# A change to a kernel

A Trainium2 kernel in Tile. Each change is traced through the code before it is run; then its result is given, and at the end why.

## The kernel

This version passes the check below. Parts that the changes do not touch are left out, as marked.

~~~python
from contextlib import ExitStack
import concourse.bass as bass
import concourse.tile as tile
from concourse import mybir
from concourse.masks import make_identity
from concourse._compat import with_exitstack
F32 = mybir.dt.float32
BF16 = mybir.dt.bfloat16
AF = mybir.ActivationFunctionType
ALU = mybir.AluOpType
PSUM = bass.MemoryType.PSUM
P = 128
GC = 2
GT = GC * P
D = 512
KD = D // P
E = 1024
KE = E // P
FF = 2048
KF = FF // P
TAPS = 4
HIST = TAPS - 1
# ... lines 23 to 27 left out
class Mixer:
    def __init__(self, name, heads, state, c_at, mup_z, mup_conv, eps, norm_after_gate):
        self.name = name
        self.heads = heads
        self.head = E // heads
        self.state = state
        self.mup_z = mup_z
        self.mup_conv = mup_conv
        self.eps = eps
        self.norm_after_gate = norm_after_gate
        self.conv = E + 2 * state
        self.tiles = self.conv // P
        self.z0 = 0
        self.h0 = E
        self.bc0 = 2 * E
        self.dt0 = E + self.conv
        self.cols = self.dt0 + heads
        self.c_tile, self.c_part = c_at
MIX_A = Mixer("a", 16, 64, (KE, 64), 1.0, 1.0, 1e-6, True)
MIX_B = Mixer("b", 64, 128, (KE + 1, 0), 0.25, 0.5, 1e-5, False)
# ... lines 48 to 81 left out
    gate_b,
    out_gamma,
    out_beta,
    out,
):
    nc = tc.nc
    NB, S, _ = x.shape
    NCH = S // P
    NT = NB * NCH
    const = ctx.enter_context(tc.tile_pool(name="const", bufs=1))
    xp = ctx.enter_context(tc.tile_pool(name="xp", bufs=6, reuse_waits="tile"))
    dr = ctx.enter_context(tc.tile_pool(name="dr", bufs=1, space=bass.MemoryType.DRAM))
    wts = ctx.enter_context(tc.tile_pool(name="wts", bufs=1))
    x_rows = x.rearrange("b (c p) d -> (b c) p d", p=P)
    out_rows = out.rearrange("b (c p) d -> (b c) p d", p=P)
    streams = [[x_rows[i] for i in range(NT)]]
    for part in ("a", "fa", "b"):
        streams.append([dr.tile([P, D], F32, tag=f"x{part}{i}", name=f"x{part}{i}") for i in range(NT)])
# ... lines 100 to 106 stand in the diff
        v = src.rearrange("(k p) n -> p k n", p=P)
        for i, (k0, k1, n0, n1) in enumerate(parts):
            eng = nc.sync if i % 2 == 0 else nc.gpsimd
            eng.dma_start(t[:, k0:k1, n0:n1], v[:, k0:k1, n0:n1])
        return t
    first_x = [load_x(x_rows, i, f"x_first{i}") for i in range(GC)]
    ident = const.tile([P, P], F32, tag="ident", name="ident")
    make_identity(nc, ident)
    ones = const.tile([P, P], F32, tag="ones", name="ones")
    nc.vector.memset(ones, 1.0)
    le = const.tile([P, P], F32, tag="le", name="le")
    nc.gpsimd.affine_select(
        out=le, in_=ones, compare_op=ALU.is_ge, fill=0.0, base=0, pattern=[[1, P]], channel_multiplier=-1
    )
    gt = const.tile([P, P], F32, tag="gt", name="gt")
    nc.gpsimd.affine_select(
        out=gt, in_=ones, compare_op=ALU.is_gt, fill=0.0, base=0, pattern=[[-1, P]], channel_multiplier=1
    )
    later = const.tile([P, P], BF16, tag="later", name="later")
    nc.vector.tensor_scalar(later, le, 1.0, -MASKED, ALU.subtract, ALU.mult)
    ident16 = const.tile([P, P], BF16, tag="ident16", name="ident16")
    nc.vector.tensor_copy(ident16, ident)
    neg_half = const.tile([P, 1], F32, tag="neg_half", name="neg_half")
    nc.vector.memset(neg_half, -0.5)
    def rsqrt(v):
        nc.gpsimd.tensor_tensor(v, v, neg_half[: v.shape[0]], ALU.pow)
    def layer_stats(pool, src, eps, tag, name, bufs=None):
        n = src.shape[0]
        st = pool.tile([P, 6], F32, tag=f"st_{tag}", name=f"st_{name}")
        nc.vector.bn_stats(st[:n], src)
        mv = pool.tile([P, 2], F32, tag=f"mv_{tag}", name=f"mv_{name}", bufs=bufs)
        nc.vector.bn_aggr(mv[:n], st[:n])
        nc.vector.tensor_scalar_add(mv[:n, 1:2], mv[:n, 1:2], eps)
        rsqrt(mv[:n, 1:2])
        return mv[:n]
    def normalize(dst, src, mv):
        nc.vector.tensor_scalar(dst, src, mv[:, 0:1], mv[:, 1:2], ALU.subtract, ALU.mult)
    def mixer(m, in_w, conv_w, conv_b, dt_bias, A_log, Dv, norm_w, out_w, src, dst, first):
        NH, HD, N = m.heads, m.head, m.state
        HB = 4
        HT = P // HD
        HALF = NH // 2
        CT = max(HD, 32)
        CG = P // CT
        HC = CT // HD
# ... lines 152 to 158 stand in the diff
            sm = stack.enter_context(tc.tile_pool(name=f"sm_{m.name}", bufs=2, reuse_waits="tile"))
            p_mm = stack.enter_context(tc.tile_pool(name=f"mm_{m.name}", bufs=3, space=PSUM))
            p_seg = stack.enter_context(tc.tile_pool(name=f"seg_{m.name}", bufs=1, space=PSUM))
            p_y = stack.enter_context(tc.tile_pool(name=f"y_{m.name}", bufs=1, space=PSUM))
            dram = stack.enter_context(tc.tile_pool(name=f"cs_{m.name}", bufs=2, space=bass.MemoryType.DRAM))
            def mm(name):
                return p_mm.tile([P, 512], F32, tag="mm", name=name)
            cuts = [(m.bc0, m.cols), (m.h0, m.h0 + 512), (m.h0 + 512, m.bc0), (m.z0, 512), (512, m.h0)]
            w_in = load_big(
                "w1", [P, KD, m.cols], in_w, f"w_in_{m.name}", [(0, KD, n0, n1) for n0, n1 in cuts]
            )
            cw = wk.tile([P, m.tiles, TAPS], F32, tag="cw", name=f"cw_{m.name}")
            nc.sync.dma_start(cw, conv_w)
            cb = wk.tile([P, m.tiles], F32, tag="cb", name=f"cb_{m.name}")
            nc.sync.dma_start(cb, conv_b)
            nw = wk.tile([P, KE], F32, tag="nw", name=f"nw_{m.name}")
            nc.sync.dma_start(nw, norm_w)
            dtb = wk.tile([P, NH], F32, tag="dtb", name=f"dtb_{m.name}")
            nc.sync.dma_start(dtb, dt_bias.partition_broadcast(P))
            Ab = wk.tile([P, NH], F32, tag="Ab", name=f"Ab_{m.name}")
            nc.sync.dma_start(Ab, A_log.partition_broadcast(P))
            Dc = wk.tile([P, KE], F32, tag="Dc", name=f"Dc_{m.name}")
            d_heads = Dv.rearrange("(e h) -> h e", h=HT)
            for h in range(HT):
                nc.sync.dma_start(
                    Dc[h * HD : (h + 1) * HD, :], d_heads[h : h + 1, :].to_broadcast([HD, KE])
                )
            w_out = load_big("w2", [P, KE, D], out_w, f"w_out_{m.name}", [(0, KE, 0, D)])
            nc.vector.tensor_scalar_mul(cw, cw, 0.5 * m.mup_conv)
            nc.vector.tensor_scalar_mul(cb, cb, 0.5)
            nc.vector.tensor_scalar_min(Ab, Ab, A_LOG_MAX)
            nc.scalar.activation(Ab, Ab, AF.Exp)
            nc.vector.tensor_scalar_mul(Ab, Ab, -A_SCALE)
            for e in range(KE):
                nc.vector.tensor_scalar_mul(w_out[:, e, :], w_out[:, e, :], nw[:, e : e + 1])
            hdts = [
                wk.tile([P, NH // HC, HW, HD], F32, tag=f"hdt{i}", name=f"hdt_{m.name}_{i}") for i in range(2)
            ]
            if HC > 1:
                for t in hdts:
                    nc.gpsimd.memset(t, 0.0)
            eye = ident.rearrange("p (r w) -> p r w", w=32)
            flags = wk.tile([P, TS + HB + 1], F32, tag="flags", name=f"flags_{m.name}")
            for i, at in enumerate([slice(t, t + 17, 16) for t in [*range(TS), *range(4, 4 + HB)]] + [slice(8, 9)]):
                nc.vector.tensor_reduce(flags[:, i : i + 1], eye[:, :, at], mybir.AxisListType.XY, ALU.add)
            pick, heads4, row8 = flags[:, :TS], flags[:, TS : TS + HB], flags[:, TS + HB :]
            pasts, sums = [], []
            for i in range(2):
                past = wk.tile([P, TS, P], F32, tag=f"past{i}", name=f"past_{m.name}_{i}")
                nc.vector.tensor_scalar_mul(past, pick.unsqueeze(2).to_broadcast([P, TS, P]), -1.0)
                nc.vector.tensor_scalar(past[:, :, 64:], past[:, :, 64:], row8, None, ALU.add)
                upto = wk.tile([P, HB, P], F32, tag=f"upto{i}", name=f"upto_{m.name}_{i}")
                nc.vector.tensor_copy(upto, heads4.unsqueeze(2).to_broadcast([P, HB, P]))
                nc.vector.scalar_tensor_tensor(
                    upto[:, :, :64], row8.unsqueeze(1).to_broadcast([P, HB, 64]), MASKED, upto[:, :, :64], ALU.mult, ALU.add
# ... lines 214 to 239 stand in the diff
                    for k in range(KD):
                        nc.tensor.matmul(
                            pd[:, :NH],
                            xnT[:, k, HIST + c * P : HIST + (c + 1) * P],
                            w_in[:, k, m.dt0 : m.dt0 + NH],
                            start=(k == 0),
# ... lines 246 to 275 stand in the diff
                        pcs[: 2 * HP, c * P : (c + 1) * P],
                        parts[:, c, :, :].rearrange("p i h -> p (i h)"),
                        le,
# ... lines 279 to 332 stand in the diff
                            nc.tensor.matmul(
                                pz[:, q * GT : (q + 1) * GT],
                                w_in[:, k, m.z0 + e * P : m.z0 + (e + 1) * P],
                                xnT[:, k, HIST:],
# ... lines 337 to 361 stand in the diff
                    for q in range(4):
                        nc.tensor.transpose(tp[:, q * P : (q + 1) * P], hs[half * 2 + q // 2][:, q % 2, cols], ident)
                    n = slice(half * HALF // HC, (half + 1) * HALF // HC)
# ... lines 365 to 371 stand in the diff
                    )
                    for r in range(2 * half, 2 * half + 2):
                        nc.gpsimd.tensor_mul(
                            hs[r][:, :, cols],
# ... lines 376 to 408 stand in the diff
                        for q in range(2):
                            at = slice(64 * q, 64 * q + 64)
                            nc.tensor.matmul(
                                sg_ps[at, r, :, at],
                                ident16[at, at],
                                later[at, at].unsqueeze(1).to_broadcast([64, HB, 64]),
                                start=True,
                                stop=False,
                                skip_group_check=True,
                            )
                    for r in range(4):
                        rows = slice(32 * r, 32 * r + 24)
                        nc.tensor.matmul(
                            sg_ps[:, r], past[rows, t, :], upto[rows], start=False, stop=True, skip_group_check=True
                        )
                    Ls = []
# ... lines 425 to 480 stand in the diff
                        sr = sq[:, 2 * r : 2 * r + 2, :]
                        if not m.norm_after_gate:
                            nc.scalar.activation(sr, yh, AF.Square)
                        nc.gpsimd.tensor_mul(yh, yh, zs[half * 2 + r][:, :, cols])
# ... lines 485 to 505 stand in the diff
                        nc.tensor.matmul(pst[:N, :], Bt, hdr[:, hsl], start=True, stop=True)
                        if begin:
# ... lines 508 to 539 stand in the diff
        stack = ExitStack()
        with stack:
            wk = stack.enter_context(tc.tile_pool(name=f"wk_f{r}", bufs=1, reuse_waits="tile"))
            sm = stack.enter_context(tc.tile_pool(name=f"sm_f{r}", bufs=4, reuse_waits="tile"))
            p_tp = stack.enter_context(tc.tile_pool(name=f"tp_f{r}", bufs=2, space=PSUM))
            p_g = stack.enter_context(tc.tile_pool(name=f"g_f{r}", bufs=2, space=PSUM))
            p_t = stack.enter_context(tc.tile_pool(name=f"t_f{r}", bufs=2, space=PSUM))
            p_c = stack.enter_context(tc.tile_pool(name=f"c_f{r}", bufs=2, space=PSUM))
            def row(src, tag, parts=P):
                t = wk.tile([parts, D], F32, tag=tag, name=f"{tag}_{r}")
                nc.gpsimd.dma_start(t, src.partition_broadcast(parts))
                return t
            def col(src, tag, n):
                t = wk.tile([P, n], F32, tag=tag, name=f"{tag}_{r}")
                nc.sync.dma_start(t, src)
                return t
            gw = wk.tile([P, KD, D], F32, tag="gw", name=f"gw_{r}")
            nc.gpsimd.dma_start(gw, gate_w.rearrange("(k p) n -> p k n", p=P))
            gb = row(gate_b, "gb")
            ing, inb = col(in_gamma, "ing", KD), col(in_beta, "inb", KD)
            agb, d2b = row(agg_b, "agb", NB), row(d2_b, "d2b", NB)
            png, pnb = col(pn_gamma, "png", KD), col(pn_beta, "pnb", KD)
            d1b = col(d1_b, "d1b", KF)
            w_agg = wk.tile([P, KD, D], F32, tag="aggbc", name=f"agg_{r}")
            nc.sync.dma_start(w_agg, agg_w.rearrange("(k p) n -> p k n", p=P))
            w_d1 = load_big("w1", [P, KD, FF], d1_w, f"d1_{r}", [(0, KD, q * D, (q + 1) * D) for q in range(FF // D)])
            d2_rows = d2_w.rearrange("(s r) n -> s r n", s=2)
            w_d2 = [load_big("w2", [P, KF // 2, D], d2_rows[0], f"d2a_{r}", [(0, KE, 0, D)])]
            t = wk.tile([P, KF // 2, D], F32, tag="d2b_w", name=f"d2b_w_{r}")
            nc.gpsimd.dma_start(t, d2_rows[1].rearrange("(k p) n -> p k n", p=P))
            w_d2.append(t)
            gam, bet, bcb = row(out_gamma, "gam"), row(out_beta, "bet"), row(bc_b, "bcb")
            def spread(ap):
                return ap.unsqueeze(2).to_broadcast([P, ap.shape[1], NB])
            def zero_columns(tag, n):
                t = wk.tile([P, n, 32], F32, tag=tag, name=f"{tag}_{r}")
                nc.gpsimd.memset(t, 0.0)
                return t
            tnT = zero_columns("tnT", KD)
            hT = zero_columns("hT", KF)
            sums = wk.tile([P, NB], F32, tag="sums", name=f"sums_{r}")
            nc.vector.tensor_copy(sums, ident[:, 0:NB])
            for g in range(1, CG):
                nc.vector.tensor_add(sums, sums, ident[:, 32 * g : 32 * g + NB])
            def to_columns(src, n, name):
                tp = p_c.tile([P, 512], F32, tag="c", name=name)
                for k in range(n):
                    nc.tensor.transpose(
                        tp[:, k * NB : (k + 1) * NB], src[:, k * P : (k + 1) * P], ident[:NB, :NB]
                    )
                return tp[:, : n * NB].rearrange("p (k b) -> p k b", k=n)
            def bank(name):
                return p_t.tile([P, D], F32, tag="t", name=name)
            def split_project(src, weight, name):
                ps = bank(name)
                n = len(weight)
                for k in range(n // CG):
                    for g in range(CG):
# ... lines 598 to 605 left out
                rows = wk.tile([P, D], F32, tag="rows", name=f"rows_{name}", bufs=2)
                nc.scalar.copy(rows, ps)
                ps = bank(f"sum_{name}")
# ... lines 609 to 618 left out
            th = wk.tile([NB, D], F32, tag="thought", name=f"thought_{r}")
# ... lines 620 to 622 left out
            for s in range(4):
# ... lines 624 to 628 left out
                ps = bank(f"d1_ps_{tag}")
# ... lines 630 to 638 left out
                hr = wk.tile([P, D], F32, tag="rows", name=f"hr_{tag}", bufs=2)
                nc.scalar.copy(hr, ps)
                tp = p_c.tile([P, 512], F32, tag="c", name=f"tph_{tag}")
# ... lines 642 to 645 left out
                bias = d1b.rearrange("p (g k) -> p k g", g=CG).unsqueeze(3).to_broadcast([P, KD, CG, NB])
# ... lines 647 to 650 left out
                ps = split_project(hT, [w_d2[k // KE][:, k % KE, :] for k in range(KF)], f"d2_ps_{tag}")
                nc.vector.tensor_add(th, th, ps)
            gated = []
            for i in range(NT):
                tag = f"{r}_{i}"
                xi = load_x(src, i, f"x_f{tag}")
                mv = layer_stats(sm, xi, 1e-5, "g", f"g{tag}", bufs=NT)
                nb = sm.tile([P, 1], F32, tag="nb", name=f"nb_{tag}", bufs=NT)
                nc.vector.scalar_tensor_tensor(nb, mv[:, 0:1], -1.0, mv[:, 1:2], ALU.mult, ALU.mult)
                xn = wk.tile([P, D], F32, tag="xn", name=f"xn_f{tag}", bufs=3)
                nc.scalar.activation(xn, xi, AF.Identity, bias=nb, scale=mv[:, 1:2])
                tp = p_tp.tile([P, 512], F32, tag="tp", name=f"tpg_{tag}")
                for k in range(KD):
                    nc.tensor.transpose(tp[:, k * P : (k + 1) * P], xn[:, k * P : (k + 1) * P], ident)
                xnT = wk.tile([P, KD, P], F32, tag="xnT", name=f"xnT_f{tag}", bufs=2)
                nc.scalar.copy(xnT.rearrange("p k t -> p (k t)"), tp)
                ps = p_g.tile([P, 512], F32, tag="g", name=f"g_ps_{tag}")
# ... lines 668 to 679 left out
            for b in range(NB):
                rep = wk.tile([P, KD, P], F32, tag="xnT", name=f"rep_{r}_{b}", bufs=2)
                nc.vector.tensor_copy(rep, thT[:, :, b : b + 1].to_broadcast([P, KD, P]))
                ps = bank(f"bc_ps_{r}_{b}")
# ... lines 684 to 688 left out
            for i in range(NT):
                tag = f"{r}_{i}"
                sg, nb, mv = gated[i]
                xi = load_x(src, i, f"x_g{tag}")
                nc.vector.scalar_tensor_tensor(sg, sg, 1.0, hbc[i // NCH], ALU.add, ALU.mult)
                o = wk.tile([P, D], F32, tag="xn", name=f"o_{tag}", bufs=3)
# ... lines 695 to 745 left out
def kernel(**inputs):
# ... lines 747 to 751 left out
    for name, lay in _INS:
# ... lines 753 to 755 left out
        args.append(nc.dram_tensor(f"in_{name}", a.shape, mybir.dt.from_np(a.dtype), kind="ExternalInput").ap())
    shape = inputs[_A + "x"].shape
    args.append(nc.dram_tensor("out_0", shape, F32, kind="ExternalOutput").ap())
# ... lines 759 to 762 left out
~~~

## The check

Each version is built for the chip and then run in the instruction-level simulator with its race detector on. The run must end, and the outputs must be finite and agree with the reference within bounds. A version can fail by a data race, a semaphore race, a deadlock, NaN or inf, wrong values, a read of memory that it has not written, or a refusal by the build. The simulator fills memory that was never written with NaN and refuses most reads of bytes that still belong to an earlier tile. Tile gives a tile its slot at its first write; tiles of one tag take their slots in the order in which the code first writes them, while other ready work may be reordered; a deadlock over slots is found when the kernel is built.

## Change 1, to the kernel above

~~~diff
--- before.py
+++ after.py
@@ -100,7 +100,7 @@
     streams.append([out_rows[i] for i in range(NT)])
     def load_x(src, i, name):
         t = xp.tile([P, D], F32, tag="x", name=name)
-        (nc.sync if i % 2 == 0 else nc.gpsimd).dma_start(t, src[i])
+        nc.sync.dma_start(t, src[i])
         return t
     def load_big(tag, shape, src, name, parts):
         t = wts.tile(shape, F32, tag=tag, name=name)
@@ -152,7 +152,8 @@
         HW = 2 * HC - 1
         TS = NH // 16
         HP = max(NH, 32)
-        LB = 3
+        LB = 4
+        FILL = 1.0
         stack = ExitStack()
         with stack:
             wk = stack.enter_context(tc.tile_pool(name=f"wk_{m.name}", bufs=1, reuse_waits="tile"))
@@ -214,26 +215,80 @@
                 )
                 pasts.append(past)
                 sums.append(upto)
-            def front(b, g, prev_xnT):
-                tag = f"{m.name}_{b}_{g}"
-                xnT = wk.tile([P, KD, HIST + GT], F32, tag="xnT", name=f"xnT_{tag}", bufs=2)
-                if g == 0:
+            gc = 0.5 * m.mup_z
+            class Group:
+                def __init__(self, b, g):
+                    self.b, self.g = b, g
+                    self.tag = f"{m.name}_{b}_{g}"
+                    self.xs = []
+                    for c in range(GC):
+                        i = b * NCH + g * GC + c
+                        self.xs.append(first[i] if i < len(first) else load_x(src, i, f"x_{self.tag}_{c}"))
+            def front(f, prev):
+                tag = f.tag
+                xnT = f.xnT = wk.tile([P, KD, HIST + GT], F32, tag="xnT", name=f"xnT_{tag}", bufs=2)
+                if prev is None:
                     nc.gpsimd.memset(xnT[:, :, 0:HIST], 0.0)
                 else:
-                    nc.gpsimd.tensor_copy(xnT[:, :, 0:HIST], prev_xnT[:, :, GT : GT + HIST])
-                xs = []
+                    nc.gpsimd.tensor_copy(xnT[:, :, 0:HIST], prev.xnT[:, :, GT : GT + HIST])
+                mv = sm.tile([P, GC, 2], F32, tag="mv_x", name=f"mv_{tag}")
                 for c in range(GC):
-                    i = b * NCH + g * GC + c
-                    xs.append(first[i] if i < len(first) else load_x(src, i, f"x_{tag}_{c}"))
-                    mv = layer_stats(sm, xs[c], 1e-5, "x", f"{tag}_{c}")
-                    xn = wk.tile([P, D], F32, tag="xn", name=f"xn_{tag}_{c}")
-                    normalize(xn, xs[c], mv)
+                    st = sm.tile([P, 6], F32, tag="st_x", name=f"st_{tag}_{c}")
+                    nc.vector.bn_stats(st, f.xs[c])
+                    nc.vector.bn_aggr(mv[:, c, :], st)
+                    nc.vector.tensor_scalar_add(mv[:, c, 1:2], mv[:, c, 1:2], 1e-5)
+                    rsqrt(mv[:, c, 1:2])
+                yield 0.0
+                xns = []
+                for c in range(GC):
+                    xn = wk.tile([P, D], F32, tag="xn", name=f"xn_{tag}_{c}", bufs=2)
+                    normalize(xn, f.xs[c], mv[:, c, :])
+                    xns.append(xn)
+                yield 0.0
+                for c in range(GC):
                     tp = mm(f"tpx_{tag}_{c}")
                     for k in range(KD):
-                        nc.tensor.transpose(tp[:, k * P : (k + 1) * P], xn[:, k * P : (k + 1) * P], ident)
+                        nc.tensor.transpose(tp[:, k * P : (k + 1) * P], xns[c][:, k * P : (k + 1) * P], ident)
                     nc.scalar.copy(
                         xnT[:, :, HIST + c * P : HIST + (c + 1) * P], tp.rearrange("p (k t) -> p k t", k=KD)
                     )
+                yield 0.9
+                f.Bc = wk.tile([N, GT], F32, tag="Bc", name=f"Bc_{tag}", bufs=2)
+                f.Cc = wk.tile([N, GT], F32, tag="Cc", name=f"Cc_{tag}", bufs=2)
+                f.hs = []
+                us = {}
+                def convolve(j):
+                    ps = mm(f"pc_{tag}_{j}")
+                    for k in range(KD):
+                        nc.tensor.matmul(
+                            ps[:, : HIST + GT],
+                            w_in[:, k, m.h0 + j * P : m.h0 + (j + 1) * P],
+                            xnT[:, k, :],
+                            start=(k == 0),
+                            stop=(k == KD - 1),
+                        )
+                    u = us[j] = wk.tile([P, GT], F32, tag="u", name=f"u_{tag}_{j}", bufs=3)
+                    nc.scalar.activation(
+                        u, ps[:, 0:GT], AF.Identity, bias=cb[:, j : j + 1], scale=cw[:, j, 0:1]
+                    )
+                    for k in range(1, TAPS):
+                        nc.vector.scalar_tensor_tensor(
+                            u, ps[:, k : k + GT], cw[:, j, k : k + 1], u, ALU.mult, ALU.add
+                        )
+                def silu(j):
+                    u = us.pop(j)
+                    th = wk.tile([P, GT], F32, tag="th", name=f"th_{tag}_{j}", bufs=2)
+                    nc.scalar.activation(th, u, AF.Tanh)
+                    if j >= KE:
+                        if j == KE:
+                            nc.vector.scalar_tensor_tensor(f.Bc, th[:N], 1.0, u[:N], ALU.add, ALU.mult)
+                        if j == m.c_tile:
+                            q = slice(m.c_part, m.c_part + N)
+                            nc.vector.scalar_tensor_tensor(f.Cc, th[q], 1.0, u[q], ALU.add, ALU.mult)
+                        return
+                    if j % 2 == 0:
+                        f.hs.append(wk.tile([P, 2, GT], F32, tag="h", name=f"h_{tag}_{j}", bufs=8))
+                    nc.vector.scalar_tensor_tensor(f.hs[-1][:, j % 2, :], th, 1.0, u, ALU.add, ALU.mult)
                 v = sm.tile([P, GC, NH], F32, tag="v", name=f"v_{tag}", bufs=1)
                 for c in range(GC):
                     pd = mm(f"pd_{tag}_{c}")
@@ -246,30 +301,41 @@
                             stop=(k == KD - 1),
                         )
                     nc.vector.tensor_add(v[:, c, :], pd[:, :NH], dtb)
-                dt = sm.tile([P, GC, NH], F32, tag="dt", name=f"dt_{tag}")
+                dt = f.dt = sm.tile([P, GC, NH], F32, tag="dt", name=f"dt_{tag}")
                 nc.vector.tensor_scalar_max(dt, v, 0.0)
                 nc.vector.scalar_tensor_tensor(v, dt, -2.0, v, ALU.mult, ALU.add)
-                exu = wk.tile([P, 512], F32, tag="t2k", name=f"exu_{tag}", bufs=3)
+                exu = wk.tile([P, 512], F32, tag="t2k", name=f"exu_{tag}", bufs=4)
                 ex, u1 = (exu[:, i * GC * NH : (i + 1) * GC * NH].rearrange("p (c h) -> p c h", c=GC) for i in (0, 1))
                 nc.scalar.activation(ex, v, AF.Exp)
+                yield 2.4
+                order = [*range(KE, m.tiles), *range(KE)]
+                convolve(order[0])
                 nc.vector.tensor_scalar_add(u1, ex, 1.0)
                 nc.scalar.activation(v, u1, AF.Ln)
+                yield 1.9
+                silu(order[0])
+                convolve(order[1])
                 nc.vector.tensor_add(dt, dt, v)
                 nc.vector.tensor_scalar_add(v, u1, -1.0)
                 nc.vector.tensor_sub(ex, ex, v)
                 nc.vector.reciprocal(u1, u1)
                 nc.vector.tensor_mul(ex, ex, u1)
                 nc.vector.tensor_add(dt, dt, ex)
-                a = sm.tile([P, GC, NH], F32, tag="a", name=f"a_{tag}")
+                a = f.a = sm.tile([P, GC, NH], F32, tag="a", name=f"a_{tag}")
                 nc.vector.tensor_mul(a, dt, Ab.unsqueeze(1).to_broadcast([P, GC, NH]))
                 nc.vector.tensor_scalar(a, a, A_MIN * A_SCALE, 1.0 / A_SCALE, ALU.max, ALU.mult)
-                parts = wk.tile([P, 512], F32, tag="t2k", name=f"parts_{tag}", bufs=3)
+                parts = wk.tile([P, 512], F32, tag="t2k", name=f"parts_{tag}", bufs=4)
                 parts = parts[:, : GC * 2 * HP].rearrange("p (c i h) -> p c i h", c=GC, i=2)
                 if HP > NH:
                     nc.gpsimd.memset(parts, 0.0)
                 hi, lo = parts[:, :, 0, :NH], parts[:, :, 1, :NH]
                 nc.vector.tensor_scalar(hi, a, A_ROUND, A_ROUND, ALU.add, ALU.subtract)
                 nc.vector.tensor_sub(lo, a, hi)
+                yield 1.9
+                silu(order[1])
+                convolve(order[2])
+                yield 1.9
+                silu(order[2])
                 pcs = mm(f"pcs_{tag}")
                 for c in range(GC):
                     nc.tensor.matmul(
@@ -279,54 +345,24 @@
                         start=True,
                         stop=True,
                     )
-                ncs = wk.tile([P, 512], F32, tag="t2k", name=f"ncs_{tag}", bufs=3)
+                ncs = wk.tile([P, 512], F32, tag="t2k", name=f"ncs_{tag}", bufs=4)
                 ncs = ncs[:, :GT].rearrange("p (c l) -> p c l", c=GC)
                 nc.scalar.mul(
                     ncs[: 2 * HP], pcs[: 2 * HP, :GT].rearrange("p (c l) -> p c l", c=GC), -1.0
                 )
-                cs = dram.tile([2, NH, GC, P], F32, tag="cs", name=f"csd_{tag}")
+                f.cs = dram.tile([2, NH, GC, P], F32, tag="cs", name=f"csd_{tag}")
                 for i in range(2):
-                    nc.sync.dma_start(cs[i], ncs[i * HP : i * HP + NH])
-                Bc = wk.tile([N, GT], F32, tag="Bc", name=f"Bc_{tag}", bufs=2)
-                Cc = wk.tile([N, GT], F32, tag="Cc", name=f"Cc_{tag}", bufs=2)
-                hs = []
-                for j in [*range(KE, m.tiles), *range(KE)]:
-                    ps = mm(f"pc_{tag}_{j}")
-                    for k in range(KD):
-                        nc.tensor.matmul(
-                            ps[:, : HIST + GT],
-                            w_in[:, k, m.h0 + j * P : m.h0 + (j + 1) * P],
-                            xnT[:, k, :],
-                            start=(k == 0),
-                            stop=(k == KD - 1),
-                        )
-                    u = wk.tile([P, GT], F32, tag="u", name=f"u_{tag}_{j}", bufs=2)
-                    nc.scalar.activation(
-                        u, ps[:, 0:GT], AF.Identity, bias=cb[:, j : j + 1], scale=cw[:, j, 0:1]
-                    )
-                    for k in range(1, TAPS):
-                        nc.vector.scalar_tensor_tensor(
-                            u, ps[:, k : k + GT], cw[:, j, k : k + 1], u, ALU.mult, ALU.add
-                        )
-                    th = wk.tile([P, GT], F32, tag="th", name=f"th_{tag}_{j}", bufs=2)
-                    nc.scalar.activation(th, u, AF.Tanh)
-                    if j >= KE:
-                        if j == KE:
-                            nc.vector.scalar_tensor_tensor(Bc, th[:N], 1.0, u[:N], ALU.add, ALU.mult)
-                        if j == m.c_tile:
-                            q = slice(m.c_part, m.c_part + N)
-                            nc.vector.scalar_tensor_tensor(Cc, th[q], 1.0, u[q], ALU.add, ALU.mult)
-                        continue
-                    if j % 2 == 0:
-                        hs.append(wk.tile([P, 2, GT], F32, tag="h", name=f"h_{tag}_{j}", bufs=8))
-                    nc.vector.scalar_tensor_tensor(hs[-1][:, j % 2, :], th, 1.0, u, ALU.add, ALU.mult)
-                return xs, xnT, dt, a, cs, Bc, Cc, hs
-            gc = 0.5 * m.mup_z
-            def gates(b, g, xnT):
-                zs = []
+                    nc.sync.dma_start(f.cs[i], ncs[i * HP : i * HP + NH])
+                yield 0.5
+                for n in range(3, len(order)):
+                    convolve(order[n])
+                    if n > 3:
+                        silu(order[n - 1])
+                    yield 1.9
+                f.zs = []
+                ready = lambda: silu(order[-1])
                 for r in range(KE // 2):
-                    tag = f"{m.name}_{b}_{g}_{r}"
-                    pz = mm(f"pz_{tag}")
+                    pz = mm(f"pz_{tag}_{r}")
                     for q in range(2):
                         e = 2 * r + q
                         for k in range(KD):
@@ -337,25 +373,69 @@
                                 start=(k == 0),
                                 stop=(k == KD - 1),
                             )
-                    tz = wk.tile([P, 512], F32, tag="t2k", name=f"tz_{tag}", bufs=3)
+                        if q == 0:
+                            ready()
+                        yield 1.75
+                    tz = wk.tile([P, 512], F32, tag="t2k", name=f"tz_{tag}_{r}", bufs=4)
                     nc.scalar.activation(tz, pz, AF.Tanh, scale=gc)
-                    z = wk.tile([P, 2, GT], F32, tag="z", name=f"z_{tag}", bufs=8)
-                    nc.vector.scalar_tensor_tensor(z.rearrange("p e t -> p (e t)"), tz, 1.0, pz, ALU.add, ALU.mult)
-                    zs.append(z)
-                return zs
+                    z = wk.tile([P, 2, GT], F32, tag="z", name=f"z_{tag}_{r}", bufs=8)
+                    f.zs.append(z)
+                    def ready(z=z, tz=tz, pz=pz):
+                        nc.vector.scalar_tensor_tensor(
+                            z.rearrange("p e t -> p (e t)"), tz, 1.0, pz, ALU.add, ALU.mult
+                        )
+                ready()
+                yield 0.0
             def heads_of(ap):
                 return ap.rearrange("p (h d) -> p h d", d=HD)
             def over_head(ap, parts, n):
                 return ap.unsqueeze(2).to_broadcast([parts, n, HD])
             def packed(t, n):
                 return t[:, n, 0::2, :]
-            def chunk(b, g, c, fr, zs, Sp):
-                xs, xnT, dt, a, cs, Bc, Cc, hs = fr
-                ci = g * GC + c
-                i = b * NCH + ci
+            def lay_sums(f, c):
+                i = f.b * NCH + f.g * GC + c
+                past, upto = pasts[i % 2], sums[i % 2]
+                for r in range(4):
+                    h0, step = (r // 2 * 8 + r % 2, 2) if CG == 4 else (4 * r, 1)
+                    rows = f.cs.rearrange("i (t h) c l -> i t h c l", t=TS)[:, :, h0 : h0 + 3 * step + 1 : step, c, :]
+                    for j in range(2):
+                        p0 = 32 * r + 16 * j
+                        nc.sync.dma_start(upto[p0 : p0 + TS], rows[j])
+                        nc.sync.dma_start(past[p0 + 4 : p0 + 8], rows[j].rearrange("t h l -> h t l"))
+            state = {"S": None, "tail": iter(())}
+            def tail(f, c, sqs):
+                i = f.b * NCH + f.g * GC + c
+                tag = f"{m.name}_{i}"
+                cols = slice(c * P, (c + 1) * P)
+                ssq = mm(f"ssq_{tag}")
+                for e in range(KE):
+                    nc.tensor.matmul(
+                        ssq[:, 0:1], sqs[e // 4][:, e % 4, :], ones[:, 0:1], start=(e == 0), stop=(e == KE - 1)
+                    )
+                rs = sm.tile([P, 1], F32, tag="rs", name=f"rs_{tag}", bufs=1)
+                nc.vector.tensor_scalar(rs, ssq[:, 0:1], 1.0 / E, m.eps, ALU.mult, ALU.add)
+                rsqrt(rs)
+                yield
+                pout = mm(f"pout_{tag}")
+                for e in range(KE):
+                    nc.tensor.matmul(
+                        pout, f.hs[e // 2][:, e % 2, cols], w_out[:, e, :], start=(e == 0), stop=(e == KE - 1)
+                    )
+                    if e == KE // 2 - 1:
+                        nc.vector.tensor_scalar_mul(rs, rs, gc)
+                        yield
+                nc.vector.scalar_tensor_tensor(f.xs[c], pout, rs, f.xs[c], ALU.mult, ALU.add)
+                nc.sync.dma_start(dst[i], f.xs[c])
+                yield
+            def chunk(f, c, following):
+                ci = f.g * GC + c
+                i = f.b * NCH + ci
                 tag = f"{m.name}_{i}"
                 cols = slice(c * P, (c + 1) * P)
                 begin, end = ci == 0, ci == NCH - 1
+                hs, zs, a, Bc, Cc = f.hs, f.zs, f.a, f.Bc, f.Cc
+                past, upto = pasts[i % 2], sums[i % 2]
+                last = state["tail"]
                 hdt = hdts[i % 2]
                 for half in range(2):
                     tp = mm(f"tph_{tag}_{half}")
@@ -365,7 +445,7 @@
                     nc.vector.tensor_mul(
                         packed(hdt, n),
                         tp.rearrange("p (n u d) -> p n u d", u=HC, d=HD),
-                        dt[:, c, half * HALF : (half + 1) * HALF]
+                        f.dt[:, c, half * HALF : (half + 1) * HALF]
                         .rearrange("p (n u) -> p n u", u=HC)
                         .unsqueeze(3)
                         .to_broadcast([P, HALF // HC, HC, HD]),
@@ -376,33 +456,22 @@
                             hs[r][:, :, cols],
                             Dc[:, 2 * r : 2 * r + 2].unsqueeze(2).to_broadcast([P, 2, P]),
                         )
-                past, upto = pasts[i % 2], sums[i % 2]
-                for r in range(4):
-                    h0, step = (r // 2 * 8 + r % 2, 2) if CG == 4 else (4 * r, 1)
-                    rows = cs.rearrange("i (t h) c l -> i t h c l", t=TS)[:, :, h0 : h0 + 3 * step + 1 : step, c, :]
-                    for j in range(2):
-                        p0 = 32 * r + 16 * j
-                        nc.sync.dma_start(upto[p0 : p0 + TS], rows[j])
-                        nc.sync.dma_start(past[p0 + 4 : p0 + 8], rows[j].rearrange("t h l -> h t l"))
-                pg = mm(f"pg_{tag}")
-                nc.tensor.matmul(pg[:, :P], Bc[:, cols], Cc[:, cols], start=True, stop=True)
+                    if half == 0:
+                        yield 1.5
+                misc = mm(f"misc_{tag}")
+                nc.tensor.matmul(misc[:, :P], Bc[:, cols], Cc[:, cols], start=True, stop=True)
+                for q, w in enumerate((le, gt, ones)):
+                    nc.tensor.matmul(misc[:, P + q * NH : P + (q + 1) * NH], w, a[:, c, :], start=True, stop=True)
+                nc.tensor.transpose(misc[:, P + 3 * NH : P + 3 * NH + N], Bc[:, cols], ident[:N, :N])
                 Gm = wk.tile([P, P], F32, tag="Gm", name=f"Gm_{tag}", bufs=2)
-                nc.vector.tensor_mul(Gm, pg[:, :P], le)
-                if not begin:
-                    pe = mm(f"pe_{tag}")
-                    nc.tensor.matmul(pe[:, :NH], le, a[:, c, :], start=True, stop=True)
-                    el = sm.tile([P, NH], F32, tag="el", name=f"el_{tag}", bufs=1)
-                    nc.scalar.activation(el, pe[:, :NH], AF.Exp)
-                if not end:
-                    pr = mm(f"pr_{tag}")
-                    nc.tensor.matmul(pr[:, :NH], gt, a[:, c, :], start=True, stop=True)
-                    er = sm.tile([P, NH], F32, tag="er", name=f"er_{tag}", bufs=1)
-                    nc.scalar.activation(er, pr[:, :NH], AF.Exp)
-                if not begin and not end:
-                    pt = mm(f"pt_{tag}")
-                    nc.tensor.matmul(pt[:N, :NH], ones[:, :N], a[:, c, :], start=True, stop=True)
-                    et = sm.tile([P, NH], F32, tag="et", name=f"et_{tag}", bufs=1)
-                    nc.scalar.activation(et[:N], pt[:N, :NH], AF.Exp)
+                nc.vector.tensor_mul(Gm, misc[:, :P], le)
+                ea = sm.tile([P, 3, NH], F32, tag="ea", name=f"ea_{tag}", bufs=1)
+                nc.scalar.activation(ea, misc[:, P : P + 3 * NH].rearrange("p (q h) -> p q h", q=3), AF.Exp)
+                el, er, et = ea[:, 0, :], ea[:, 1, :], ea[:, 2, :]
+                Bt = wk.tile([P, N], F32, tag="Bt", name=f"Bt_{tag}")
+                nc.scalar.copy(Bt, misc[:, P + 3 * NH : P + 3 * NH + N])
+                next(last, None)
+                yield 1.5
                 def decays(t):
                     sg_ps = p_seg.tile([P, 4, HB, P], F32, tag="seg", name=f"seg_{tag}_{t}")
                     for r in range(4):
@@ -425,56 +494,55 @@
                     for r0 in (0, 2):
                         L = wk.tile([P, 2, HB, P], F32, tag="L", name=f"L_{tag}_{t}_{r0}", bufs=LB)
                         nc.scalar.activation(L, sg_ps[:, r0 : r0 + 2], AF.Exp)
+                        Ls.append(L)
+                    return Ls
+                def weigh(Ls):
+                    for L in Ls:
                         Lr = L.rearrange("p r h l -> p (r h) l")
                         nc.vector.tensor_mul(Lr, Lr, Gm.unsqueeze(1).to_broadcast([P, 2 * HB, P]))
-                        Ls.append(L)
-                    return Ls
-                sqs = []
-                for half in range(2):
-                    hsl = slice(half * 512, (half + 1) * 512)
-                    if CG == 4:
-                        todo = [(t, r, L[:, r % 2]) for t in (2 * half, 2 * half + 1) for r, L in zip(range(4), [L for L in decays(t) for _ in range(2)])]
-                    else:
-                        if half == 0:
-                            Ls = decays(0)
-                        todo = [(0, 2 * half + i, Ls[half][:, i]) for i in range(2)]
+                def inner(t, r, L, py, started):
+                    for hq in range(HB):
+                        if CG == 4:
+                            e, cg, u = 2 * t + r // 2, hq, r % 2
+                        else:
+                            e, cg, u = 2 * r + hq // 2, hq % 2, 0
+                        h = e * HT + cg * HC + u
+                        nc.tensor.matmul(
+                            py[cg * CT : (cg + 1) * CT, e % 4, :],
+                            hdt[:, h // HC, u : u + HC, :],
+                            L[:, r % 2, hq, :],
+                            start=not started[cg],
+                            stop=False,
+                            skip_group_check=True,
+                        )
+                        started[cg] = True
+                tmps = []
+                def from_state():
+                    for half in range(2):
+                        hsl = slice(half * 512, (half + 1) * 512)
+                        po = mm(f"po_{tag}_{half}")
+                        nc.tensor.matmul(po, Cc[:, cols], state["S"][:, hsl], start=True, stop=True)
+                        tmp = wk.tile([P, 512], F32, tag="yo", name=f"yo_{tag}_{half}", bufs=2)
+                        nc.vector.tensor_mul(
+                            heads_of(tmp), heads_of(po), over_head(el[:, half * HALF : (half + 1) * HALF], P, HALF)
+                        )
+                        tmps.append(tmp)
+                def open_y(half):
                     py = p_y.tile([P, 4, P], F32, tag="y", name=f"py_{tag}_{half}")
                     if not begin:
-                        po = mm(f"po_{tag}_{half}")
-                        nc.tensor.matmul(po, Cc[:, cols], Sp[:, hsl], start=True, stop=True)
-                        tmp = wk.tile([P, 512], F32, tag="t2k", name=f"yo_{tag}_{half}", bufs=3)
-                        nc.vector.tensor_mul(
-                            heads_of(tmp),
-                            heads_of(po),
-                            over_head(el[:, half * HALF : (half + 1) * HALF], P, HALF),
-                        )
                         for q in range(4):
                             nc.tensor.matmul(
                                 py[:, q, :],
-                                tmp[:, q * P : (q + 1) * P],
+                                tmps[half][:, q * P : (q + 1) * P],
                                 ident,
                                 start=(q == 0),
                                 stop=False,
                                 skip_group_check=True,
                             )
-                    started = [not begin] * CG
-                    for t, r, L in todo:
-                        for hq in range(HB):
-                            if CG == 4:
-                                e, cg, u = 2 * t + r // 2, hq, r % 2
-                            else:
-                                e, cg, u = 2 * r + hq // 2, hq % 2, 0
-                            h = e * HT + cg * HC + u
-                            nc.tensor.matmul(
-                                py[cg * CT : (cg + 1) * CT, e % 4, :],
-                                hdt[:, h // HC, u : u + HC, :],
-                                L[:, hq, :],
-                                start=not started[cg],
-                                stop=False,
-                                skip_group_check=True,
-                            )
-                            started[cg] = True
-                    sq = wk.tile([P, 4, P], F32, tag="t2k", name=f"sq_{tag}_{half}", bufs=3)
+                    return py, [not begin] * CG
+                sqs = []
+                def close_y(half, py):
+                    sq = wk.tile([P, 4, P], F32, tag="sq", name=f"sq_{tag}_{half}", bufs=4)
                     for r in range(2):
                         yh = hs[half * 2 + r][:, :, cols]
                         nc.vector.tensor_add(yh, py[:, 2 * r : 2 * r + 2, :], yh)
@@ -485,21 +553,10 @@
                         if m.norm_after_gate:
                             nc.scalar.activation(sr, yh, AF.Square, scale=gc)
                     sqs.append(sq)
-                if not end:
-                    hdr = wk.tile([P, E], F32, tag="hdr", name=f"hdr_{tag}")
-                    nc.gpsimd.tensor_mul(
-                        hdr.rearrange("p (n u d) -> p n u d", u=HC, d=HD),
-                        packed(hdt, slice(0, NH // HC)),
-                        er.rearrange("p (n u) -> p n u", u=HC).unsqueeze(3).to_broadcast([P, NH // HC, HC, HD]),
-                    )
-                    tp = mm(f"tpb_{tag}")
-                    nc.tensor.transpose(tp[:, :N], Bc[:, cols], ident[:N, :N])
-                    Bt = wk.tile([P, N], F32, tag="Bt", name=f"Bt_{tag}")
-                    nc.scalar.copy(Bt, tp[:, :N])
-                    if begin:
-                        Sp = wk.tile([N, E], F32, tag="S", name=f"S_{tag}")
-                    else:
-                        nc.gpsimd.tensor_mul(heads_of(Sp), heads_of(Sp), over_head(et[:N], N, NH))
+                def to_state():
+                    if end:
+                        state["S"] = None
+                        return
                     for half in range(2):
                         hsl = slice(half * 512, (half + 1) * 512)
                         pst = mm(f"pst_{tag}_{half}")
@@ -508,32 +565,100 @@
                             nc.vector.tensor_copy(Sp[:, hsl], pst[:N, :])
                         else:
                             nc.vector.tensor_add(Sp[:, hsl], Sp[:, hsl], pst[:N, :])
-                ssq = mm(f"ssq_{tag}")
-                for e in range(KE):
-                    nc.tensor.matmul(
-                        ssq[:, 0:1], sqs[e // 4][:, e % 4, :], ones[:, 0:1], start=(e == 0), stop=(e == KE - 1)
+                    state["S"] = Sp
+                L0 = decays(0)
+                next(last, None)
+                if not begin:
+                    from_state()
+                if not end:
+                    hdr = wk.tile([P, E], F32, tag="hdr", name=f"hdr_{tag}")
+                    nc.gpsimd.tensor_mul(
+                        hdr.rearrange("p (n u d) -> p n u d", u=HC, d=HD),
+                        packed(hdt, slice(0, NH // HC)),
+                        er.rearrange("p (n u) -> p n u", u=HC).unsqueeze(3).to_broadcast([P, NH // HC, HC, HD]),
                     )
-                rs = sm.tile([P, 1], F32, tag="rs", name=f"rs_{tag}", bufs=1)
-                nc.vector.tensor_scalar(rs, ssq[:, 0:1], 1.0 / E, m.eps, ALU.mult, ALU.add)
-                rsqrt(rs)
-                nc.vector.tensor_scalar_mul(rs, rs, gc)
-                pout = mm(f"pout_{tag}")
-                for e in range(KE):
-                    nc.tensor.matmul(
-                        pout, hs[e // 2][:, e % 2, cols], w_out[:, e, :], start=(e == 0), stop=(e == KE - 1)
-                    )
-                nc.vector.scalar_tensor_tensor(xs[c], pout, rs, xs[c], ALU.mult, ALU.add)
-                nc.sync.dma_start(dst[i], xs[c])
-                return Sp
+                    if begin:
+                        Sp = wk.tile([N, E], F32, tag="S", name=f"S_{tag}")
+                    else:
+                        Sp = state["S"]
+                        nc.gpsimd.tensor_mul(heads_of(Sp), heads_of(Sp), over_head(et[:N], N, NH))
+                yield 1.5
+                weigh(L0)
+                if CG == 4:
+                    L1 = decays(1)
+                    next(last, None)
+                    yield 2.0
+                    weigh(L1)
+                    py, on = open_y(0)
+                    for r in range(4):
+                        inner(0, r, L0[r // 2], py, on)
+                    L2 = decays(2)
+                    yield 2.5
+                    weigh(L2)
+                    for r in range(4):
+                        inner(1, r, L1[r // 2], py, on)
+                    close_y(0, py)
+                    to_state()
+                    yield 2.0
+                    L3 = decays(3)
+                    yield 2.5
+                    weigh(L3)
+                    py, on = open_y(1)
+                    for r in range(4):
+                        inner(2, r, L2[r // 2], py, on)
+                    yield 2.0
+                    for r in range(4):
+                        inner(3, r, L3[r // 2], py, on)
+                    close_y(1, py)
+                else:
+                    next(last, None)
+                    yield 2.5
+                    to_state()
+                    yield 1.5
+                    for half in range(2):
+                        py, on = open_y(half)
+                        for r in range(2):
+                            inner(0, 2 * half + r, L0[half], py, on)
+                        close_y(half, py)
+                        yield 4.0
+                if following is not None:
+                    lay_sums(*following)
+                state["tail"] = tail(f, c, sqs)
+                yield 2.0
             groups = [(b, g) for b in range(NB) for g in range(NCH // GC)]
-            fr, Sp = front(*groups[0], None), None
-            zs = gates(*groups[0], fr[1])
-            for n, (b, g) in enumerate(groups):
-                for c in range(GC):
-                    Sp = chunk(b, g, c, fr, zs, Sp)
-                if n + 1 < len(groups):
-                    fr = front(*groups[n + 1], fr[1])
-                    zs = gates(*groups[n + 1], fr[1])
+            with tc.manual_schedule(
+                engines={
+                    mybir.EngineType.PE,
+                    mybir.EngineType.DVE,
+                    mybir.EngineType.Activation,
+                    mybir.EngineType.Pool,
+                }
+            ):
+                f = Group(*groups[0])
+                for _ in front(f, None):
+                    pass
+                lay_sums(f, 0)
+                coming = Group(*groups[1])
+                for n in range(len(groups)):
+                    ahead, pieces = coming, iter(())
+                    if ahead is not None:
+                        pieces = front(ahead, f if ahead.b == f.b else None)
+                    coming = Group(*groups[n + 2]) if n + 2 < len(groups) else None
+                    due = 0.0
+                    for c in range(GC):
+                        following = (f, c + 1) if c + 1 < GC else (None if ahead is None else (ahead, 0))
+                        for us in chunk(f, c, following):
+                            due += us * FILL
+                            while due > 0.0:
+                                piece = next(pieces, None)
+                                if piece is None:
+                                    break
+                                due -= piece
+                    for _ in pieces:
+                        pass
+                    f = ahead
+                for _ in state["tail"]:
+                    pass
     def ffn(r, src, dst):
         CG = P // 32
         KQ = KF // CG
~~~

### Trace

**Step 1. The hunks in order.**
- `load_x`: the alternate gpsimd queue goes; all x loads are on `nc.sync` (tag "x", 6 slots).
- `LB` 3 to 4, new `FILL`: tag "L".
- `front` becomes a generator over a `Group`. It touches "mv_x", "st_x", "xn" (now 2), "u" (3), "t2k" (4), "Bc", "Cc", "h", "dt", "a", and the DRAM "cs". `gates` is folded in ("z", pz banks).
- `lay_sums` takes over the `past`/`upto` DMAs; `tail` takes over ssq/pout.
- `chunk`: four small banks become one `misc`; "el"/"er"/"et" become "ea"; new tags "yo", "sq"; `decays` and `weigh` are split.
- The driver interleaves generators under `tc.manual_schedule` for PE, DVE, Activation and Pool. SP is not listed.

**Step 2. Constants.** MIX_A: NH=16, HD=64, N=64, CG=2, HC=1, TS=1, 9 conv tiles. MIX_B: NH=64, HD=16, N=128, CG=4, HC=2, TS=4, 10 conv tiles. PSUM: mm 3 banks, seg 4·4·128·4 B = 8 KiB = 4 banks, y 1 bank; eight in all, as before.

**Step 3. SBUF.** The growth is about 21 KiB. For MIX_B, in KiB: const 2.6, xp 12, w1 4·2368·4 B = 37, w2 16. The wk pool: hdt 12, past and upto 8, xnT 8.1, xn 4, Bc/Cc 4, u 3, th 2, h 16, z 16, t2k 8, Gm and Bt 1.5, L 16, yo 4, sq 8, hdr 4, S 4, small 0.8; together 119.4. sm is about 3.4. The sum is near 190.4, against about 208 usable in the Trainium skill's SBUF page. It fits with more than 5 KiB over.

**Step 4. Fixed order and mm slots.** With four engines in code order, a tile whose slot is freed only by a later instruction can hang the build. Which mm tiles live across a yield? `convolve`, pd, tpx and pcs are read before their yields. pz crosses: after q=0, `ready()` closes the previous pz, so one is live at each yield. On resuming after q=1, the next pz opens before `ready()`: two live. In `tail`, ssq is closed by `rs`; pout crosses one yield. Taken together at most: pout + pz_r + pz_{r+1} = 3, equal to `bufs=3`. `from_state` runs with pout open: pout + one pz + po = 3, and po0 is read before po1 is written. tph and misc come when pout is not open. Slots come from a free pool, so pout being older than po0 does not bar the next tile from po0's slot. The count is tight and holds.

**Step 5. "h", 8 slots, 4 per group.** During chunk(ahead, 0) the old group's last chunk still owes `pout`, which reads its `f.hs`. Does a third group's h get written before that? Due before the third `next(last, None)` is 1.5·3 = 4.5. First trip: pieces 0.0, 0.0, 0.9, 2.4 leave −1.8; second −0.3; third 1.2, piece 1.9 leaves −0.7. That last piece ends at `convolve(order[0])`. The first h write for A is in `silu(order[1])`, after the yield of 2.5; for B it is later still. The third `next(last)` has by then issued the rest of pout in both branches. Eight suffice.

**Step 6. Other slots.** u: one to two live against 3, since `silu(order[n-1])` follows each `convolve(order[n])`; for n=3, `silu(order[2])` was already issued. t2k: exu, parts, ncs at most, later two tz; 4 slots. L for B: L0 and L1 fill 4; `inner(0, …L0…)` precedes `decays(2)`, and `inner(1, …)` precedes `decays(3)`. sq: two of chunk i are read at the first `next(last)` of chunk i+1, before new ones. yo: 2, read in `open_y` of the same chunk. Bc, Cc, a, dt, xnT: f's are last read in its chunks, or by front(ahead), before the third group writes. ea, Bt, hdr, rs: one live each, and none is rewritten before its readers are issued.

**Step 7. "x", 6 slots.** At iteration n, groups n, n+1, n+2 hold six, and the tail of n−1 still holds `f.xs[1]`: seven wanted. The load is a sync DMA and SP is outside the manual engines, so the load waits while `nc.sync.dma_start(dst[i], f.xs[c])` goes first. Its readers are in front(n+2), issued an iteration later. No engine instruction ahead of that tail needs it. With the gpsimd queue this load would stand in Pool order; the first hunk removes that.

**Step 8. `lay_sums` order.** lay_sums(ahead, 0) is called at the end of chunk(f, 1), before the drain of `pieces`. Is `ahead.cs` written by then? Pieces to there cost 9.5; chunk 0 alone gives 18.5 (A) or 17.5 (B). The parity (i+1)%2 was last read by `decays` in chunk i−1. The cs of f_prev was last read by lay_sums(f_prev, 1). All precede.

**Step 9. `misc`.** Columns end at 128+3·NH+N: A 240, B 448, within 512. Each group is one matmul with start and stop; later starts clear bits, not data, as the PSUM page of the Trainium skill states, and nothing accumulates there. All 3·NH columns on all 128 partitions are written before the Exp. The sums are of non-positive a, so Exp cannot overflow. DVE and ACT reads of the bank are ordered by Tile's bank tracking. `et[:N]` equals the former value since `ones` columns are alike.

**Step 10. State and y.** po reads `state["S"]`, then Pool scales it, then `to_state` adds pst: the old order. At begin, `Sp` is first written by `tensor_copy`; at end `to_state` returns before naming Sp. `open_y(1)` uses saved `tmps`, so the updated S is not read. `L[:, r % 2, hq, :]` with `L0[r // 2]` (B) and `L0[half]` (A) selects the old planes. `on` is shared between inner(0) and inner(1), so start is set once per cg. `z` is first written by `ready()`, the last one after the loop, and the drain precedes its readers in `close_y`.

**Step 11. Operands and ends.** Pool touches only SBUF. `z` has one PSUM input, and Gm too. Three `next(last)` calls match the three yields of `tail`; the final tail is drained. `groups[1]` needs two groups; shapes are not printed, but NB batches make this likely. The left-out call of `mixer` cannot be judged.

**Step 12. Weighing.** No fault was reached. The riskiest access is the third mm slot, closed by `ready()` after q==0 and by the three-slot pool. Next is "h", closed by the third `next(last, None)`. The forecast is a pass, with a slot deadlock as the main remaining risk.

Verdict before the run: it passes the check (chance of passing: 82 in 100).

### Result

The version passed the check.

## Why change 1 passed

A near version deadlocked:

~~~text
DeadlockException: Deadlock detected!
Tile d1_0_8806 (needed by I-8808, InstDMACopy from kernel.py::110) is waiting for a slot of tag 'w1' of pool 'wts' (bufs=1); all of that tag's slots are held by w_in_a_200.
Tile d2a_0_8811 (needed by I-8812, InstDMACopy from kernel.py::110) is waiting for a slot of tag 'w2' of pool 'wts' (bufs=1); all of that tag's slots are held by w_out_a_219.
Tile x_a_0_3_1_1023 (needed by I-1024, InstDMACopy from kernel.py::103) is waiting for a slot of tag 'x' of pool 'xp' (bufs=6); all of that tag's slots are held by x_a_0_1_0_519, x_a_0_1_1_521, x_a_0_2_0_523, x_a_0_2_1_525, x_a_0_3_0_1021, x_first1_164.
[cut]
~~~

From that version to this one:

~~~diff
--- before.py
+++ after.py
@@ -101,5 +101,5 @@
     def load_x(src, i, name):
         t = xp.tile([P, D], F32, tag="x", name=name)
-        (nc.sync if i % 2 == 0 else nc.gpsimd).dma_start(t, src[i])
+        nc.sync.dma_start(t, src[i])
         return t
     def load_big(tag, shape, src, name, parts):
~~~

The tightest place is tag "x", with `bufs=6`. At the second trip of the driver, `coming = Group(*groups[n + 2])` loads group 3 while groups 1 and 2 hold four slots. `x_first1` still waits for its tail, which runs only inside the following `chunk`. The loads of group 3 therefore make seven tiles.

The near run shows this. `x_a_0_3_1_1023` waits, and the six holders are the tiles of groups 1 and 2, `x_a_0_3_0_1021` and `x_first1_164`.

That load has i = 7, which is odd, so the near version put it on `nc.gpsimd`. Pool stands in `tc.manual_schedule`, so its code order is kept. The load then precedes `rsqrt(rs)` of the tail, a Pool operation. That tail must finish with `nc.sync.dma_start(dst[i], f.xs[c])` before `x_first1` frees its slot, so the two wait on each other. The message names the holders but not `rsqrt(rs)`; that link is likely, read from the code. The `w1` and `w2` waits look like consequences.

`nc.sync.dma_start(t, src[i])` takes the load off Pool. SP is not in the `engines` set, so the waiting load does not hold the tail back. The deciding rule, that listed engines keep code order, comes from the code together with the message.

On a chip. No chip run of this version is shown, and a pass in the simulator leaves that open.

The trace in hindsight. The forecast was right. Step 7 decided it: six tiles held, a seventh wanted, SP outside the manual set, and "With the gpsimd queue this load would stand in Pool order". The near run's list of holders agrees with that count. Step 7 did not name `rsqrt(rs)` as the Pool work behind the load, and step 12 ranked the third mm slot as riskiest, while the near run broke on tag "x".

Step 1 miscounts: the diff folds five small banks into `misc`, namely `pg`, `pe`, `pr`, `pt` and `tpb`, and not four. Nothing later rests on that count. Recounted: the 21 KiB growth, 37 KiB for w1, 119.4 KiB for wk, 9.5 to the `cs` write, 18.5 and 17.5 per chunk.

The pass settles the slot doubts of steps 4 to 7 for the simulated shapes. Steps 7 and 11 rested partly on left-out lines or on the builder's freedom with SP.

To carry over. When a manual schedule fixes an engine's order, check each DMA issued from that engine: if its tile waits for a slot, the work that frees the slot must not stand later on the same engine. Here the prefetch loads left the Pool queue.
